# A change to a kernel

A Trainium2 kernel in raw Bass. Each change is traced through the code before it is run; then its result is given, and at the end why.

## The inputs

From the reference program:

~~~python
kernel_name = 'mk_decoder_preln_d1_seqx_r2_4d5424'
~~~

The reference program's inputs, by name, type and shape:

~~~text
x: float32 [4, 1024, 512]
ctx_1024: float32 [4, 64, 512]
L0_attn_W_qkv: float32 [512, 3072]
L0_attn_W_out: float32 [1024, 512]
L0_xattn_Wq: float32 [512, 512]
L0_xattn_Wk: float32 [512, 512]
L0_xattn_Wv: float32 [512, 512]
L0_xattn_Wo: float32 [512, 512]
L0_xattn_bo: float32 [512]
L0_xattn_Wbeta: float32 [16, 512]
L0_xattn_bbeta: float32 [16]
L0_xattn_Walpha: float32 [16, 512]
L0_xattn_balpha: float32 [16]
L0_xattn_gq: float32 [32]
L0_xattn_bq: float32 [32]
L0_xattn_gk: float32 [32]
L0_xattn_bk: float32 [32]
L0_ffn_router_w: float32 [512, 8]
L0_ffn_router_b: float32 [8]
L0_ffn_we_gate: float32 [8, 512, 512]
L0_ffn_we_up: float32 [8, 512, 512]
L0_ffn_we_down: float32 [8, 512, 512]
~~~

## The kernel

This version passes the check below. Parts that the changes do not touch are left out, as marked.

~~~python
from contextlib import ExitStack
import concourse.bass as bass
from concourse import mybir
import numpy as np
F32 = mybir.dt.float32
F32R = mybir.dt.float32r
BF16 = mybir.dt.bfloat16
I32 = mybir.dt.int32
U32 = mybir.dt.uint32
ALU = mybir.AluOpType
ACT = mybir.ActivationFunctionType
AXX = mybir.AxisListType.X
P = 128
B, T, D = 4, 1024, 512
TOK = B * T
NT = TOK // P
ET = D // P
H, HD = 16, 64
SCALE = HD ** -0.5
assert SCALE == 0.125
GH = 4
G = H // GH
QT = T // P
GW = 3 * GH * HD
WCOLS = ET * GW
XH, XD = 16, 32
# ... lines 27 to 35 stand in the diff
C_TOK, C_TOP, C_GAP = D, D + 1, D + 2
CREDIT = 2
MASKED = -1e30
def program(nc, io):
    dram = {}
    def scratch(name, shape, dt):
        dram[name] = nc.dram_tensor("scr_" + name, shape, dt).ap()
        return dram[name]
    scratch("xnT", (B, D, T), F32)
# ... lines 45 to 50 left out
    scratch("hs", (NE * REG + BLK, HW), F32)
    with ExitStack() as keep:
        scan = {
            "k2": keep.enter_context(nc.sbuf_tensor("scan_k", [P, TC, XD], F32)),
            "v2": keep.enter_context(nc.sbuf_tensor("scan_v", [P, TC, XD // 2], F32)),
            "ab": keep.enter_context(nc.sbuf_tensor("scan_ab", [P, 2, TC], F32)),
        }
        context_phase(nc, io, dram, scan)
# ... lines 59 to 66 stand in the diff
class Room:
    def __init__(self, nc, name):
        self.nc, self.name, self.ctx, self.sems = nc, name, ExitStack(), []
    def __enter__(self):
        return self
    def __exit__(self, *a):
# ... lines 73 to 76 left out
    def sb(self, name, shape, dt=F32):
        return self.ctx.enter_context(self.nc.sbuf_tensor(self.name + name, shape, dt))
    def ps(self, name, shape, dt=F32):
        return self.ctx.enter_context(self.nc.psum_tensor(self.name + name, shape, dt))
# ... lines 81 to 83 left out
def wait_alone(eng, sem, value, counter):
    eng.wait_ge(sem, value)
    eng.sem_inc(counter, 1)
class Chain:
    def __init__(self, eng, sem, base=0, counter=None):
        self.eng, self.sem, self.base, self.n, self.counter = eng, sem, base, 0, counter
    def do(self, ins):
        ins.then_inc(self.sem, 1)
        self.n += 1
        return self.n
    def sync(self):
        if self.counter is None:
            self.eng.wait_ge(self.sem, self.base + self.n)
        else:
            wait_alone(self.eng, self.sem, self.base + self.n, self.counter)
    def step(self, ins):
        self.do(ins)
        self.sync()
def context_phase(nc, io, dram, scan):
    with Room(nc, "c_") as rm:
# ... lines 104 to 119 left out
        ident = rm.sb("ident", [P, P])
# ... lines 121 to 124 left out
        st = rm.sb("st", [P, 6, XH])
        gt = rm.sb("gt", [P, CT, 2 * XH])
        gt2 = rm.sb("gt2", [P, CT, 2 * XH])
        pT = [rm.ps(f"pT{i}", [P, 512]) for i in range(2)]
        pK = rm.ps("pK", [P, 512])
        pV = rm.ps("pV", [P, 512])
        pG = rm.ps("pG", [P, 512])
        pX = [rm.ps(f"pX{i}", [P, 512]) for i in range(2)]
        s_any = rm.sem("any")
# ... lines 134 to 144 left out
        s_id = rm.sem("id")
# ... lines 146 to 149 left out
        s_mm = rm.sem("mm")
# ... lines 151 to 164 left out
        def _(sp):
# ... lines 166 to 175 left out
            for c in range(CT):
                rows = slice(c * P, (c + 1) * P)
# ... lines 178 to 182 left out
            for half in range(2):
                for b in range(B):
                    p0 = half * B * XH + b * XH
                    dst = slice(p0, p0 + XH)
                    rows = slice(b * TC, (b + 1) * TC)
# ... lines 188 to 198 left out
        def _(gp):
            gp.memset(eps[:, :], EPS).then_inc(s_eps, 1)
            def load(b, half):
                rows = io["x"][bass.ds(b * T + half * T // 2, T // 2), :]
# ... lines 203 to 223 left out
        def _(act):
            def norm_batch(b):
                def ln_scale(t):
                    act.wait_ge(s_mv, b * QT + t + 1)
                    act.activation(sd[:, t % 2:t % 2 + 1], mv[:, t % 2, 1:2], ACT.Sqrt, bias=eps[:, 0:1],
                                   scale=1.0).then_inc(s_sd, 1)
# ... lines 230 to 259 left out
        def _(pe):
            def norm_batch(b):
                for t in range(QT):
                    pe.wait_ge(s_xn, b * QT + t + 1)
                    pe.wait_ge(s_xs, b * QT + t - 2 + 1 + CREDIT)
                    for e in range(ET):
                        mm = pe.transpose(pX[t % 2][:, e * P:(e + 1) * P], xn[:, t % 2, e * P:(e + 1) * P],
# ... lines 267 to 271 left out
            for c in range(CT):
                for e in range(ET):
                    mm = pe.transpose(pT[c][:, e * P:(e + 1) * P], ctx[:, c, e * P:(e + 1) * P], ident[:, :])
                mm.then_inc(s_tr, 1)
            for c in range(CT):
# ... lines 277 to 281 left out
                for out, w, n in ((pK, wk, D), (pV, wv, D), (pG, wg, 2 * XH)):
                    for e in range(ET):
                        mm = pe.matmul(out[:, 0:n], ctxT[:, e, c * P:(c + 1) * P], w[:, e, :],
# ... lines 285 to 354 left out
def attention_phase(nc, io, dram, scan):
    with Room(nc, "a_") as rm:
# ... lines 357 to 359 left out
        raw = rm.sb("raw", [P, 2, T])
# ... lines 361 to 376 left out
        ident = rm.sb("ident", [P, P])
# ... lines 378 to 382 left out
        S = [rm.ps(f"S{i}", [P, T // (1 + i)]) for i in range(2)]
        PT = [rm.ps(f"PT{i}", [P, 512]) for i in range(2)]
        O = rm.ps("O", [P, 512])
# ... lines 386 to 388 left out
        s_tab = rm.sem("tab")
# ... lines 390 to 397 left out
        s_rm = rm.sem("rm")
# ... lines 399 to 404 left out
        s_nb = rm.sem("nb")
# ... lines 406 to 414 left out
        NG = B * G
        U = NG * GH * QT
# ... lines 417 to 420 left out
        TURN = (5, 6, 9, 10)
# ... lines 422 to 637 left out
        def _(pe):
# ... lines 639 to 685 left out
            def turn(u):
                qt = tile_of(u)
                k = pt_index(u)
                pe.wait_ge(s_exp, u + 1)
                for s in range(uses[u % QT]):
                    if k + s >= 2:
                        pe.wait_ge(s_ptlo, k + s - 1)
                    for kt in range(4 * s, min(qt + 1, 4 * s + 4)):
                        mm = pe.transpose(PT[(k + s) % 2][:, (kt % 4) * P:(kt % 4 + 1) * P],
                                          pb[u % 2][:, kt * P:(kt + 1) * P], ident[:, :])
                    mm.then_inc(s_ptfull, 1)
            def values(k):
# ... lines 698 to 705 left out
                for part, ready in ((0, s_pthi), (1, s_ptlo)):
                    pe.wait_ge(ready, done)
                    for kt in range(nk):
                        c0 = P if kt == nk - 1 else 0
                        mm = pe.matmul(O[:, c0:2 * P], v2[:, n % 2, kt, h, :, :].rearrange("p a d -> p (a d)"),
# ... lines 711 to 821 left out
        def _(dve):
# ... lines 823 to 828 left out
            def rope_mult(i, j):
                c, a = j // 2, j % 2
                z = ("q", i, j)
                first, second = (cos, sin) if a == 0 else (sin, cos)
# ... lines 833 to 892 left out
def memory_phase(nc, io, dram, route):
    with Room(nc, "m_") as rm:
# ... lines 895 to 914 left out
        hT = rm.sb("hT", [P, 2, ET, P])
# ... lines 916 to 919 left out
        bq = rm.sb("bq", [P, 1])
        ident = rm.sb("ident", [P, P])
        zero = rm.sb("zero", [P, BLK // P, HW])
        eps = rm.sb("eps", [P, 1])
        tri = rm.sb("tri", [P, P], BF16)
# ... lines 925 to 933 stand in the diff
        rs = rm.sb("rs", [P, 2])
        hs1 = rm.sb("hs1", [P, 2, XH])
        hs2 = rm.sb("hs2", [P, 2, XH])
        hs3 = rm.sb("hs3", [P, 2, XH])
        lg = rm.sb("lg", [P, NE])
# ... lines 939 to 943 left out
        cum = rm.sb("cum", [P, NE], BF16)
        pr = rm.sb("pr", [P, NE])
        junk = rm.sb("junk", [P, NE])
        pf = rm.sb("pf", [P, 2, 2])
        pi = rm.sb("pi", [P, QT, 2], I32)
# ... lines 949 to 955 stand in the diff
        names = (
            "any c pool w wh wl "
            "bd mwp mwh mwl "
            "attl0 attl1 xl0 xl1 "
            "an ahi alo A x2 x2b "
            "bn mv sd rs n2 hn "
            "T nhi nlo Q "
            "hmean qc sq hvar hsd hrs qn "
            "qf qhi qlo M x3 "
            "hT R rt dc ms rank cumd cnt pos "
# ... lines 966 to 973 left out
        CR = 2
# ... lines 975 to 992 left out
        done = {"n": "nlo", "q": "qf", "h": "hT"}
# ... lines 994 to 1000 left out
        def turned(kind, r, j):
            at, base = nth(turns, r, 3, kind, j)
            return base + at + 1 + CR
        order = [(k, i) for i in range(NT + LAG) for k in range(2) if 0 <= i - 2 * k < NT]
        def lnorm(r, i, k):
            at, base = nth(order, r, 2, k, i)
# ... lines 1007 to 1015 left out
        def _(sp):
# ... lines 1017 to 1029 left out
            def load_memory(b):
                for h in range(4):
                    src = dram["mem"][bass.ds(b, 1)].rearrange("o (q h) i j -> h (o i) q j", h=4)[h]
# ... lines 1033 to 1046 left out
            def step(r, i):
                if i == LAG and here(r, QT):
                    wait_alone(sp, s["mwp"], 4 * (r + 1) + CR, s["any"])
                    load_memory(r + 1)
                if here(r, i + 2):
                    load(r, i + 2)
                if here(r, i - 2):
                    t = r * QT + i - 2
                    wait_alone(sp, s["x3"], t + 1 + CR, s["any"])
                    sp.dma_start(io["out"][bass.ds(t * P, P), :], x3[:, i % 2, :]).then_inc(s[f"st3{i % 2}"], 16)
# ... lines 1057 to 1063 left out
            for e in range(NE):
                z = sp.value_load(route["tab"][0:1, 3, e:e + 1], min_val=0, max_val=(NE - 1) * REG + TOK)
                sp.dma_start(dram["hs"][bass.ds(z, BLK), :].rearrange("(a p) d -> p a d", p=P),
                             zero[:, :, :]).then_inc(s["zero"], 16)
            sp.dma_start(dram["hs"][NE * REG:NE * REG + BLK, :].rearrange("(a p) d -> p a d", p=P),
                         zero[:, :, :]).then_inc(s["zero"], 16)
            sp.wait_ge(s["zero"], 16 * (NE + 1))
        @block.gpsimd
        def _(gp):
            pool = Chain(gp, s["pool"])
            pool.do(gp.memset(bd[:, :, :], 0.0))
            pool.do(gp.memset(zero[:, :, :], 0.0))
            pool.do(gp.memset(eps[:, :], EPS))
# ... lines 1077 to 1083 stand in the diff
                                     base=-1, pattern=[[1, P]], channel_multiplier=-1))
            pool.step(gp.tensor_copy(itf[:, :], it[:, :]))
            pool.step(gp.tensor_copy(tok[:, :], itok[:, :]))
# ... lines 1087 to 1092 stand in the diff
            def att_scale(r, j):
                gp.wait_ge(s[f"attl{j % 2}"], 48 * (r * QT // 2 + j // 2 + 1))
                gp.tensor_tensor(att[:, j % 2, :, :], att[:, j % 2, :, :], rb[:, j % 2, :, :],
                                 ALU.mult).then_inc(s["an"], 1)
            def step(r, i):
                t = r * QT + i
                if here(r, i):
                    gp.wait_ge(s["x2"], t + 1 + CR)
                    if after(r, i, 4):
                        gp.wait_ge(s["x3"], t - 3 + CR)
                    gp.tensor_tensor(x2b[:, i % 4, :], x2[:, i % 2, :], bo[:, :], ALU.add).then_inc(s["x2b"], 1)
                if here(r, i - 1):
                    j = i - 1
                    gp.wait_ge(s["hrs"], t)
                    if after(r, j, 2):
                        gp.wait_ge(s["T"], turned("q", r, j - 2))
                    gp.tensor_tensor(qn[:, j % 2, :].rearrange("p (h j) -> p h j", h=XH),
                                     qc[:, j % 2, :].rearrange("p (h j) -> p h j", h=XH),
                                     hs3[:, j % 2, :].unsqueeze(2).broadcast_to([P, XH, XD]),
                                     ALU.mult).then_inc(s["qn"], 1)
                if here(r, i + 2):
                    att_scale(r, i + 2)
                if here(r, i - 4):
                    j = i - 4
                    wait_alone(gp, s["pos"], t - 4 + 1 + CR, s["any"])
                    for k in range(2):
                        gp.indirect_dma_start(dram["hs"][:, :],
                                              bass.IndirectOffsetOnAxis(ap=pi[:, j % QT, k:k + 1], axis=0),
                                              hn[:, j % QT, :], None).then_inc(s[f"sc{j % 4}"], 16)
                    if after(r, j, 2):
                        gp.wait_ge(s[f"sc{(j - 2) % 4}"], 32 * (r * QT // 4 + (j - 2) // 4 + 1))
                        gp.sem_inc(s["scd"], 1)
# ... lines 1125 to 1127 left out
            for k in range(4):
                gp.wait_ge(s[f"sc{k}"], 32 * NT // 4)
        @block.tensor
        def _(pe):
            pe.sem_inc(s["mwp"], CR)
# ... lines 1133 to 1139 stand in the diff
                return pe.matmul(out, lhs(1), rhs(0), start=False, stop=k == n - 1)
            def step(r, i):
                t = r * QT + i
                def turn(kind, lag, src, ready):
                    pe.wait_ge(s[ready], t - lag + 1)
                    wait_turn(pe, r, kind, i - lag)
                    for e in range(ET):
                        mm = pe.transpose(pT[slot(kind, r, i - lag)][:, e * P:(e + 1) * P],
                                          src[:, e * P:(e + 1) * P], ident[:, :])
                    mm.then_inc(s["T"], 1)
                def att_out(f0, f1):
                    for f in range(f0, f1):
                        mm = parts(pA[i % 2][:, :], lambda a: ap[:, i % 2, a, f, :],
# ... lines 1153 to 1156 left out
                if here(r, i):
                    pe.wait_ge(s["alo"], t + 1 + CR)
# ... lines 1159 to 1183 left out
                if here(r, i - 1):
                    pe.wait_ge(s["nlo"], t + CR)
                    pe.wait_ge(s["qc"], t - 1 + CR)
                    for e in range(ET):
                        mm = parts(pQ[:, :], lambda a: nT[:, (i - 1) % 2, a, e, :],
                                   lambda a: ww[:, a, (8 + e) * D:(9 + e) * D], e, ET)
                    mm.then_inc(s["Q"], 1)
                if here(r, i - 2):
# ... lines 1192 to 1195 left out
                    for e in range(ET):
                        mm = parts(pM[:, :], lambda a: qT[:, i % 2, a, e, :],
                                   lambda a: mw[:, a, e, :], e, ET)
                    mm.then_inc(s["M"], 1)
                if here(r, i - 3):
                    pe.wait_ge(s["hT"], t - 2 + CR)
                    pe.wait_ge(s["rt"], t - 3 + CR)
                    for e in range(ET):
                        mm = pe.matmul(pR[:, 0:NE], hT[:, (i - 3) % 2, e, :], rw[:, e, :],
                                       start=e == 0, stop=e == ET - 1)
                    mm.then_inc(s["R"], 1)
# ... lines 1207 to 1210 left out
        def _(act):
            act.sem_inc(s["qf"], CR)
            act.sem_inc(s["hT"], CR)
            act.sem_inc(s["ahi"], CR)
            act.wait_ge(s["w"], 64)
# ... lines 1216 to 1222 stand in the diff
                act.wait_ge(s["x2"], t - 1 + CR)
                act.activation(ap[:, j % 2, 0, :, :], att[:, j % 2, :, :], ACT.Copy).then_inc(s["ahi"], 1)
            def step(r, i):
                t = r * QT + i
                if here(r, i - 1):
                    act.wait_ge(s["T"], turned("n", r, i - 1))
                    act.wait_ge(s["qc"], t - 2 + CR)
                    act.activation(nT[:, (i - 1) % 2, 0, :, :],
                                   pT[slot("n", r, i - 1)][:, :].rearrange("p (e t) -> p e t", e=ET),
                                   ACT.Copy).then_inc(s["nhi"], 1)
                if here(r, i - 2):
                    act.wait_ge(s["T"], turned("q", r, i - 2))
                    if after(r, i - 2, 1):
                        act.wait_ge(s["qlo"], t - 2)
                    act.activation(qf[:, :], pT[slot("q", r, i - 2)][:, :], ACT.Identity, bias=bq[:, 0:1],
                                   scale=gq[:, 0:1]).then_inc(s["qf"], 1)
                    act.wait_ge(s["x3"], t - 3 + CR)
                    act.wait_ge(s["qf"], t - 1 + CR)
                    act.activation(qT[:, i % 2, 0, :, :], qf[:, :].rearrange("p (e t) -> p e t", e=ET),
                                   ACT.Copy).then_inc(s["qhi"], 1)
                if here(r, i + 1):
                    att_high(r, i + 1)
                if here(r, i):
                    act.wait_ge(s["mv"], lnorm(r, i, 0))
                    act.activation(sd[:, 0:1], mv[:, 0, 1:2], ACT.Sqrt, bias=eps[:, 0:1]).then_inc(s["sd"], 1)
                b = memory_of(r, i)
                if b is not None:
                    for q in range(4):
                        act.wait_ge(s["mwp"], 4 * b + q + 1 + CR)
                        act.activation(mw[:, 0, q, :], product_bank(i, q)[:, :], ACT.Copy).then_inc(s["mwh"], 1)
                if here(r, i - 3):
                    act.wait_ge(s["T"], turned("h", r, i - 3))
                    act.wait_ge(s["rt"], t - 4 + CR)
                    act.activation(hT[:, (i - 3) % 2, :, :],
                                   pT[slot("h", r, i - 3)][:, :].rearrange("p (e t) -> p e t", e=ET),
                                   ACT.Copy).then_inc(s["hT"], 1)
                if here(r, i - 1):
                    act.wait_ge(s["qc"], t + CR)
                    act.activation(sq[:, :], qc[:, (i - 1) % 2, :], ACT.Square).then_inc(s["sq"], 1)
                    act.wait_ge(s["hvar"], 2 * t)
                    act.activation(hs2[:, (i - 1) % 2, :], hs1[:, (i - 1) % 2, :], ACT.Sqrt, bias=eps[:, 0:1],
                                   scale=1.0 / XD).then_inc(s["hsd"], 1)
                if here(r, i - 2):
                    act.wait_ge(s["mv"], lnorm(r, i, 1))
                    act.activation(sd[:, 1:2], mv[:, 1, 1:2], ACT.Sqrt, bias=eps[:, 0:1]).then_inc(s["sd"], 1)
# ... lines 1268 to 1270 left out
        def _(dve):
            for k in ("x2", "x3", "alo", "nlo", "qc", "rt", "pos", "mwl"):
                dve.sem_inc(s[k], CR)
            dve.sem_inc(s["st30"], 16)
            dve.sem_inc(s["st31"], 16)
            for i in range(3):
                o = slice(i * WPIECE, (i + 1) * WPIECE)
# ... lines 1278 to 1284 stand in the diff
            def att_low(r, j):
                dve.wait_ge(s["ahi"], r * QT + j + 1 + CR)
                dve.tensor_tensor(ap[:, j % 2, 1, :, :], att[:, j % 2, :, :],
                                  ap[:, j % 2, 0, :, :].bitcast(F32), ALU.subtract).then_inc(s["alo"], 1)
            def norm(r, i, k, src, dst, sem):
                c = lnorm(r, i, k)
                dve.bn_stats(st[:, k, :], src).then_inc(s["bn"], 1)
                wait_alone(dve, s["bn"], c, s["any"])
                dve.bn_aggr(mv[:, k, :], st[:, k, :]).then_inc(s["mv"], 1)
# ... lines 1294 to 1296 left out
                dve.tensor_scalar(dst, src, mv[:, k, 0:1], rs[:, k:k + 1], ALU.subtract,
                                  ALU.mult).then_inc(s[sem], 1)
            def step(r, i):
                if here(r, i - 1):
                    j = i - 1
                    dve.wait_ge(s["nhi"], r * QT + j + 1)
                    dve.tensor_tensor(nT[:, j % 2, 1, :, :],
                                      pT[slot("n", r, j)][:, :].rearrange("p (e t) -> p e t", e=ET),
                                      nT[:, j % 2, 0, :, :].bitcast(F32), ALU.subtract).then_inc(s["nlo"], 1)
# ... lines 1306 to 1363 left out
                if here(r, i - 3):
# ... lines 1365 to 1379 left out
                    dve.tensor_scalar(m1[:, :], iota8[:, :], idx[:, j % 2, 0:1], None,
                                      ALU.is_equal).then_inc(s["dc"], 1)
# ... lines 1382 to 1385 left out
                if here(r, i - 4):
# ... lines 1387 to 1390 left out
                    dve.tensor_tensor(pr[:, :], pW[:, 0:NE], base[:, :], ALU.add).then_inc(s["cnt"], 1)
                    dve.tensor_tensor(cum[:, :], cum[:, :], msum[:, j % 2, :], ALU.add).then_inc(s["cumd"], 1)
                    dve.wait_ge(s["cnt"], u + 1)
                    for k in range(2):
                        if k:
                            dve.wait_ge(s["cnt"], u + 2)
                        dve.scalar_tensor_tensor(out=junk[:, :], in0=iota8[:, :], scalar=idx[:, j % 2, k:k + 1],
                                                 in1=pr[:, :], op0=ALU.is_equal, op1=ALU.mult,
                                                 accum_out=pf[:, j % 2, k:k + 1]).then_inc(s["cnt"], 1)
                    dve.wait_ge(s["cnt"], u + 3)
                    dve.wait_ge(s["cumd"], c)
                    dve.tensor_copy(pi[:, j % QT, :], pf[:, j % 2, :]).then_inc(s["pos"], 1)
                    dve.sem_inc(s["cnt"], 1)
            att_low(0, 0)
            sweep(dve, step)
# ... lines 1406 to 1415 stand in the diff
            E, before, t0, t1 = (tb[:, k, :] for k in range(4))
            ch.do(dve.memset(tb[:, 0:2, :], 0.0))
            ch.sync()
            for e in range(NE):
                ch.step(dve.tensor_scalar(t0, itf[:, :], end[:, e:e + 1], None, ALU.is_ge))
                ch.step(dve.tensor_tensor(E, E, t0, ALU.add))
                ch.step(dve.scalar_tensor_tensor(out=before, in0=t0, scalar=nb[:, e:e + 1], in1=before,
                                                 op0=ALU.mult, op1=ALU.add))
            ch.step(dve.tensor_tensor(before, itf[:, :], before, ALU.subtract))
            ch.step(dve.tensor_scalar(before, before, float(BLK), None, ALU.mult))
            ch.step(dve.tensor_scalar(t1, E, NE - 0.5, None, ALU.is_lt))
            ch.step(dve.tensor_tensor(before, before, t1, ALU.mult))
            ch.step(dve.scalar_tensor_tensor(out=t0, in0=E, scalar=float(REG), in1=before,
                                             op0=ALU.mult, op1=ALU.add))
            ch.step(dve.tensor_copy(route["tab"][:, 1, :], t0))
            ch.step(dve.tensor_scalar(route["expert"][:, :], E, NE - 1.0, None, ALU.min))
            ch.step(dve.tensor_copy(route["tab"][:, 0, :], route["expert"][:, :]))
            ch.step(dve.tensor_tensor(cnt[:, :], cnt[:, :], base[:, :], ALU.add))
            dve.tensor_copy(route["tab"][:, 3, 0:NE], cnt[:, :]).then_inc(s["fin"], 1)
def expert_phase(nc, io, dram, route):
    with Room(nc, "e_") as rm:
        WM = ET * D
        RT = BLK // P
        raw = rm.sb("raw", [P, 3, WM])
        w = rm.sb("w", [P, 3, 2, WM], F32R)
        rows = rm.sb("rows", [P, RT, HW])
        nxt = rm.sb("nxt", [P, RT, 4])
        side = rm.sb("side", [P, RT])
        arg = rm.sb("arg", [P, RT])
# ... lines 1445 to 1636 stand in the diff
    def rows(w):
        return w.reshape(-1, P, w.shape[1]).transpose(1, 0, 2).reshape(P, -1)
    a = {k: np.ascontiguousarray(v) for k, v in inputs.items()}
    q, k, v = np.split(a["L0_attn_W_qkv"], 3, axis=1)
    def two(w, i):
        return w.reshape(D, H, HD // 2, 2)[:, 2 * i:2 * i + 2].transpose(0, 3, 1, 2)
    wqk = [rows(np.concatenate([two(q, i), two(k, i)], axis=2).reshape(D, 2 * P)) for i in range(H // 2)]
    wvs = [rows(v[:, g * GH * HD:(g + 1) * GH * HD]) for g in range(G)]
    tail = np.concatenate([rows(a["L0_attn_W_out"]), rows(a["L0_xattn_Wq"].T)], axis=1)
    freqs = 1.0 / np.float32(10000.0) ** (np.arange(0, HD, 2, dtype=np.float32) / np.float32(HD))
    angles = (np.arange(T, dtype=np.float32)[:, None] * freqs.astype(np.float32)[None, :]).astype(np.float32)
    rot = np.tile(angles.T, (GH, 1))
# ... lines 1649 to 1664 left out
    io = {n[3:]: nc.dram_tensor(n, x.shape, mybir.dt.from_np(x.dtype), kind="ExternalInput").ap()
          for n, x in arrays.items()}
    io["out"] = nc.dram_tensor("out", (TOK + BLK, D), F32, kind="ExternalOutput").ap()
# ... lines 1668 to 1670 left out
~~~

## The check

Each version is built for the chip and then run in the instruction-level simulator with its race detector on. The run must end, and the outputs must be finite and agree with the reference within bounds. A version can fail by a data race, a semaphore race, a deadlock, NaN or inf, wrong values, a read of memory that it has not written, or a refusal by the build. The simulator fills memory that was never written with NaN and refuses most reads of bytes that still belong to an earlier tile.

## Change 1, to the kernel above

~~~diff
--- before.py
+++ after.py
@@ -27,9 +27,10 @@
 TC = 64
 CT = B * TC // P
 NE = 8
-BLK = 512
+BLK = 256
 REG = TOK + BLK
 NBLK = (2 * TOK) // BLK + NE - 1
+NTAB = NBLK + 3
 EPS = 1e-5
 EPS_NORM = 1e-12
 HW = D + 4
@@ -59,8 +60,8 @@
         attention_phase(nc, io, dram, scan)
     with ExitStack() as keep:
         route = {
-            "expert": keep.enter_context(nc.sbuf_tensor("expert", [P, 32], F32)),
-            "tab": keep.enter_context(nc.sbuf_tensor("tab", [P, 4, 32], I32)),
+            "expert": keep.enter_context(nc.sbuf_tensor("expert", [P, NTAB], F32)),
+            "tab": keep.enter_context(nc.sbuf_tensor("tab", [P, 4, NTAB], I32)),
         }
         memory_phase(nc, io, dram, route)
         expert_phase(nc, io, dram, route)
@@ -925,9 +926,11 @@
         ones = rm.sb("ones", [P, P], BF16)
         iota8 = rm.sb("iota8", [P, NE])
         base = rm.sb("base", [P, NE])
-        it = rm.sb("it", [P, 32], I32)
+        it = rm.sb("it", [P, NTAB], I32)
         itok = rm.sb("itok", [P, QT], I32)
-        itf = rm.sb("itf", [P, 32])
+        itf = rm.sb("itf", [P, NTAB])
+        thr = rm.sb("thr", [P, TOK // BLK])
+        over = rm.sb("over", [P, NE, TOK // BLK])
         st = rm.sb("st", [P, 2, 6])
         mv = rm.sb("mv", [P, 2, 2])
         sd = rm.sb("sd", [P, 2])
@@ -949,7 +952,7 @@
         cnt = rm.sb("cnt", [P, NE])
         nb = rm.sb("nb", [P, NE])
         end = rm.sb("end", [P, NE])
-        tb = rm.sb("tb", [P, 8, 32])
+        tb = rm.sb("tb", [P, 4, NTAB])
         pA = [rm.ps(f"A{i}", [P, 512]) for i in range(2)]
         pQ, pM, pR, pW = (rm.ps(n, [P, 512]) for n in "QMRW")
         pT = [rm.ps(f"T{i}", [P, 512]) for i in range(2)]
@@ -1077,7 +1080,7 @@
             pool.do(gp.memset(tri[:, :], 1.0))
             pool.do(gp.memset(ones[:, :], 1.0))
             pool.do(gp.memset(cum[:, :], 0.0))
-            pool.do(gp.iota(it[:, :], pattern=[[1, 32]], base=0, channel_multiplier=0))
+            pool.do(gp.iota(it[:, :], pattern=[[1, NTAB]], base=0, channel_multiplier=0))
             pool.do(gp.iota(itok[:, :], pattern=[[P, QT]], base=-QT * P, channel_multiplier=1))
             pool.sync()
             pool.do(gp.affine_select(out=tri[:, :], in_=tri[:, :], compare_op=ALU.is_ge, fill=0.0,
@@ -1087,6 +1090,7 @@
             pool.do(gp.tensor_scalar(zero[:, :, C_TOK:C_TOK + 1], tok[:, 0:BLK // P].unsqueeze(2),
                                      float(TOK + QT * P), None, ALU.add))
             pool.do(gp.tensor_copy(iota8[:, :], itf[:, 0:NE]))
+            pool.do(gp.tensor_scalar(thr[:, :], itf[:, 0:TOK // BLK], float(BLK), None, ALU.mult))
             pool.step(gp.tensor_scalar(base[:, :], itf[:, 0:NE], float(REG), None, ALU.mult))
             gp.wait_ge(s["c"], 16 * 7)
             gp.sem_inc(s["scd"], QT)
@@ -1133,7 +1137,7 @@
             pe.sem_inc(s["T"], CR)
             pe.wait_ge(s["wl"], 3)
             pe.wait_ge(s["c"], 16 * 7)
-            pe.wait_ge(s["pool"], 14)
+            pe.wait_ge(s["pool"], 15)
             def parts(out, lhs, rhs, k, n):
                 pe.matmul(out, lhs(0), rhs(0), start=k == 0, stop=False)
                 pe.matmul(out, lhs(0), rhs(1), start=False, stop=False)
@@ -1216,7 +1220,7 @@
             for i in range(3):
                 act.activation(ww[:, 0, i * WPIECE:(i + 1) * WPIECE], wraw[i], ACT.Copy).then_inc(s["wh"], 1)
             act.wait_ge(s["c"], 16 * 7)
-            act.wait_ge(s["pool"], 14)
+            act.wait_ge(s["pool"], 15)
             def att_high(r, j):
                 t = r * QT + j
                 act.wait_ge(s["an"], t + 1)
@@ -1278,7 +1282,7 @@
                 dve.wait_ge(s["wh"], i + 1)
                 dve.tensor_tensor(ww[:, 1, o], wraw[i], ww[:, 0, o].bitcast(F32),
                                   ALU.subtract).then_inc(s["wl"], 1)
-            dve.wait_ge(s["pool"], 14)
+            dve.wait_ge(s["pool"], 15)
             dve.wait_ge(s["wl"], 3)
             dve.tensor_copy(hn[:, :, D:HW], tok[:, :].unsqueeze(2).broadcast_to([P, QT, HW - D])).then_inc(s["aux"], 1)
             dve.wait_ge(s["c"], 16 * 7)
@@ -1406,10 +1410,9 @@
             ch = Chain(dve, s["tb"])
             dve.wait_ge(s["tot"], 1)
             ch.step(dve.tensor_copy(cnt[:, :], pW[:, 0:NE]))
-            ch.step(dve.tensor_scalar(nb[:, :], cnt[:, :], 0.0, None, ALU.is_gt))
-            for m in range(1, TOK // BLK):
-                ch.step(dve.scalar_tensor_tensor(out=nb[:, :], in0=cnt[:, :], scalar=float(m * BLK), in1=nb[:, :],
-                                                 op0=ALU.is_gt, op1=ALU.add))
+            ch.step(dve.tensor_tensor(over[:, :, :], cnt[:, :].unsqueeze(2).broadcast_to([P, NE, TOK // BLK]),
+                                      thr[:, :].unsqueeze(1).broadcast_to([P, NE, TOK // BLK]), ALU.is_gt))
+            ch.step(dve.tensor_reduce(nb[:, :], over[:, :, :], AXX, ALU.add))
             ch.step(dve.tensor_copy(end[:, 0:1], nb[:, 0:1]))
             for e in range(1, NE):
                 ch.step(dve.tensor_tensor(end[:, e:e + 1], end[:, e - 1:e], nb[:, e:e + 1], ALU.add))
@@ -1445,192 +1448,248 @@
         gate = rm.sb("gate", [P, RT])
         wt = rm.sb("wt", [P, RT])
         dest = rm.sb("dest", [P, RT], I32)
-        hT = rm.sb("hT", [P, 2, ET, BLK], F32R)
-        sil = rm.sb("sil", [P, 2, BLK])
-        a32 = rm.sb("a32", [P, 2, BLK])
-        aT = rm.sb("aT", [P, 2, ET, BLK], F32R)
+        hT = rm.sb("hT", [P, RT, 2, D], F32R)
+        sil = rm.sb("sil", [P, RT, D])
+        a32 = rm.sb("a32", [P, RT, D])
+        aT = rm.sb("aT", [P, RT, 2, D], F32R)
         y = rm.sb("y", [P, RT, D])
         ident = rm.sb("ident", [P, P])
+        part = rm.sb("part", [P, 1], I32)
+        partf = rm.sb("partf", [P, 1])
+        same = rm.sb("same", [P, NTAB])
+        first = rm.sb("first", [P, NTAB])
+        source = rm.sb("source", [P, 3, NTAB], I32)
+        ix = rm.sb("ix", [P, 3], I32)
         pT, pG, pU, pY = ([rm.ps(f"{n}{i}", [P, 512]) for i in range(2)] for n in "TGUY")
-        names = "any id rows rawg rawu rawd whi wlo T thi tlo G U sil mul ahi alo Y y st added nxt side arg gate wt".split()
+        names = ("any id rows raw0 raw1 raw2 whi0 whi1 whi2 wlo0 wlo1 wlo2 Th thi tlo Ta ahi alo G U sil mul "
+                 "Y y st0 st1 added nxt side arg gate wt part src ix").split()
         s = {k: rm.sem(k) for k in names}
+        CR = 2
+        HALF = WM // 2
+        SKIP = 1 << 16
         block = rm.ctx.enter_context(nc.Block())
         @block.sync
         def _(sp):
-            def entry(kind, j, top):
-                return sp.value_load(route["tab"][0:1, kind, bass.ds(j, 1)], min_val=0, max_val=top)
             def load_rows(j):
-                r = entry(1, j, NE * REG)
+                r = sp.value_load(route["tab"][0:1, 1, bass.ds(j, 1)], min_val=0, max_val=NE * REG)
                 sp.dma_start(rows[:, :, :], dram["hs"][bass.ds(r, BLK), :].rearrange("(t p) d -> p t d", p=P)
                              ).then_inc(s["rows"], 16)
-            def load_weight(k, e):
-                sp.dma_start(raw[:, k, :], io["we"][bass.ds(e, 1), k].rearrange("o p n -> (o p) n")
-                             ).then_inc(s[("rawg", "rawu", "rawd")[k]], 16)
             sp.dma_start(ident[:, :], io["ident"]).then_inc(s["id"], 16)
             load_rows(0)
-            e0 = entry(0, 0, NE - 1)
-            for k in range(3):
-                load_weight(k, e0)
             with sp.Fori(0, NBLK) as j:
-                e = entry(0, j + 1, NE - 1)
-                wait_alone(sp, s["tlo"], 4 * j + 4 + 2, s["any"])
+                wait_alone(sp, s["Th"], 2 * j + 2, s["any"])
+                wait_alone(sp, s["nxt"], j + 1, s["any"])
                 load_rows(j + 1)
-                for k in range(2):
-                    wait_alone(sp, s["wlo"], 3 * j + k + 1, s["any"])
-                    load_weight(k, e)
-                wait_alone(sp, s["wlo"], 3 * j + 3, s["any"])
-                load_weight(2, e)
-            for k in ("rows", "rawg", "rawu", "rawd"):
-                sp.wait_ge(s[k], 16 * (NBLK + 1))
+            sp.wait_ge(s["rows"], 16 * (NBLK + 1))
         @block.gpsimd
         def _(gp):
+            gp.iota(part[:, :], pattern=[[0, 1]], base=0, channel_multiplier=1).then_inc(s["part"], 1)
+            gp.wait_ge(s["part"], 1)
+            gp.tensor_copy(partf[:, :], part[:, :]).then_inc(s["part"], 1)
+            gp.wait_ge(s["src"], 7)
+            we = io["we"].rearrange("e k p n -> (e k p) n")
+            def point(j):
+                gp.tensor_copy(ix[:, :].unsqueeze(2), source[:, :, bass.ds(j, 1)]).then_inc(s["ix"], 1)
+            def fetch(k):
+                gp.indirect_dma_start(raw[:, k, :], None, we, bass.IndirectOffsetOnAxis(ap=ix[:, k:k + 1], axis=0),
+                                      bounds_check=NE * 3 * P - 1, oob_is_err=False).then_inc(s[f"raw{k}"], 16)
+            def add_rows(t):
+                gp.indirect_dma_start(io["out"][:, :],
+                                      bass.IndirectOffsetOnAxis(ap=dest[:, t:t + 1], axis=0),
+                                      y[:, t, :], None, compute_op=ALU.add).then_inc(s[f"st{t}"], 16)
+            point(0)
+            gp.wait_ge(s["ix"], 1)
+            for k in range(3):
+                fetch(k)
+            for k in range(3):
+                gp.wait_ge(s[f"raw{k}"], 16)
+            point(1)
+            gp.wait_ge(s["ix"], 2)
+            for k in range(2):
+                wait_alone(gp, s[f"wlo{k}"], 2, s["any"])
+                fetch(k)
             with gp.Fori(0, NBLK) as j:
-                for t in range(RT):
-                    wait_alone(gp, s["y"], 4 * j + t + 1 + 2, s["any"])
-                    gp.indirect_dma_start(io["out"][:, :],
-                                          bass.IndirectOffsetOnAxis(ap=dest[:, t:t + 1], axis=0),
-                                          y[:, t, :], None, compute_op=ALU.add).then_inc(s["st"], 16)
-                gp.wait_ge(s["st"], 16 * RT * j + 16 * RT)
+                wait_alone(gp, s["wlo2"], 2 * j + 2, s["any"])
+                fetch(2)
+                wait_alone(gp, s["y"], 2 * j + 1 + CR, s["any"])
+                add_rows(0)
+                wait_alone(gp, s["st0"], 16 * j + 16, s["any"])
+                for k in range(3):
+                    wait_alone(gp, s[f"raw{k}"], 16 * j + 32, s["any"])
+                point(j + 2)
+                wait_alone(gp, s["ix"], j + 3, s["any"])
+                for k in range(2):
+                    wait_alone(gp, s[f"wlo{k}"], 2 * j + 4, s["any"])
+                    fetch(k)
+                wait_alone(gp, s["y"], 2 * j + 2 + CR, s["any"])
+                add_rows(1)
+                gp.wait_ge(s["st1"], 16 * j + 16)
                 gp.sem_inc(s["added"], 1)
-        def split(eng, j, k, part):
-            if part == 0:
-                eng.wait_ge(s[("rawg", "rawu", "rawd")[k]], 16 * (j + 1))
-                eng.activation(w[:, k, 0, :], raw[:, k, :], ACT.Copy).then_inc(s["whi"], 1)
-            else:
-                eng.wait_ge(s["whi"], 3 * j + k + 1)
-                eng.tensor_tensor(w[:, k, 1, :], raw[:, k, :], w[:, k, 0, :].bitcast(F32),
-                                  ALU.subtract).then_inc(s["wlo"], 1)
+            for k in range(2):
+                gp.wait_ge(s[f"raw{k}"], 16 * (NBLK + 2))
+            gp.wait_ge(s["raw2"], 16 * (NBLK + 1))
         @block.tensor
         def _(pe):
             def parts(out, lhs, rhs, k):
                 pe.matmul(out, lhs(0), rhs(0), start=k == 0, stop=False)
                 pe.matmul(out, lhs(0), rhs(1), start=False, stop=False)
                 return pe.matmul(out, lhs(1), rhs(0), start=False, stop=k == ET - 1)
-            def turn(j, e):
+            def turn_rows(j, t):
                 pe.wait_ge(s["rows"], 16 * (j + 1))
-                pe.wait_ge(s["tlo"], 4 * j + e - 1 + 2)
-                for t in range(RT):
-                    mm = pe.transpose(pT[e % 2][:, t * P:(t + 1) * P], rows[:, t, e * P:(e + 1) * P],
-                                      ident[:, :])
-                mm.then_inc(s["T"], 1)
-            def down(t, f0, f1):
+                pe.wait_ge(s["tlo"], 2 * j + t + CR)
+                for e in range(ET):
+                    mm = pe.transpose(pT[1][:, e * P:(e + 1) * P], rows[:, t, e * P:(e + 1) * P], ident[:, :])
+                mm.then_inc(s["Th"], 1)
+            def turn_act(j, t):
+                pe.wait_ge(s["mul"], 2 * j + t + 1 + CR)
+                pe.wait_ge(s["alo"], 2 * j + t + CR)
+                for f in range(ET):
+                    mm = pe.transpose(pT[0][:, f * P:(f + 1) * P], a32[:, t, f * P:(f + 1) * P], ident[:, :])
+                mm.then_inc(s["Ta"], 1)
+            def product(j, k, out, t, sem):
+                if t == 0:
+                    pe.wait_ge(s[f"wlo{k}"], 2 * j + 2)
+                if k == 0:
+                    pe.wait_ge(s["tlo"], 2 * j + t + 1 + CR)
+                    pe.wait_ge(s["mul"], 2 * j + t - 1 + CR)
+                for e in range(ET):
+                    mm = parts(out[t][:, :], lambda a: hT[:, t, a, e * P:(e + 1) * P],
+                               lambda a: w[:, k, a, e * D:(e + 1) * D], e)
+                mm.then_inc(s[sem], 1)
+            def down(j, t, f0, f1):
+                if f0 == 0:
+                    pe.wait_ge(s["alo"], 2 * j + t + 1 + CR)
+                    pe.wait_ge(s["y"], 2 * j + t - 1 + CR)
+                    if t == 0:
+                        pe.wait_ge(s["wlo2"], 2 * j + 2)
                 for f in range(f0, f1):
-                    mm = parts(pY[t % 2][:, :], lambda a: aT[:, a, f, t * P:(t + 1) * P],
+                    mm = parts(pY[t][:, :], lambda a: aT[:, t, a, f * P:(f + 1) * P],
                                lambda a: w[:, 2, a, f * D:(f + 1) * D], f)
                 return mm
             pe.wait_ge(s["id"], 16)
-            for e in range(ET):
-                turn(0, e)
+            for t in range(RT):
+                turn_rows(0, t)
             with pe.Fori(0, NBLK) as j:
-                pe.wait_ge(s["tlo"], 4 * j + 4 + 2)
-                for f in range(ET):
-                    pe.wait_ge(s["mul"], 4 * j + f - 1 + 2)
-                    for k, out, sem in ((0, pG, "G"), (1, pU, "U")):
-                        if f == 0:
-                            pe.wait_ge(s["wlo"], 3 * j + k + 1)
-                        for e in range(ET):
-                            mm = parts(out[f % 2][:, :],
-                                       lambda a: w[:, k, a, e * D + f * P:e * D + (f + 1) * P],
-                                       lambda a: hT[:, a, e, :], e)
-                        mm.then_inc(s[sem], 1)
-                    if f in (1, 2):
-                        turn(j + 1, f - 1)
-                pe.wait_ge(s["alo"], 4 * j + 3)
-                pe.wait_ge(s["wlo"], 3 * j + 3)
-                for t in range(2):
-                    pe.wait_ge(s["y"], 4 * j + t - 1 + 2)
-                    down(t, 0, ET - 1)
-                pe.wait_ge(s["alo"], 4 * j + 4)
-                for t in range(2):
-                    down(t, ET - 1, ET).then_inc(s["Y"], 1)
-                for t in range(2, RT):
-                    turn(j + 1, t)
-                    pe.wait_ge(s["y"], 4 * j + t - 1 + 2)
-                    down(t, 0, ET).then_inc(s["Y"], 1)
+                product(j, 0, pG, 0, "G")
+                product(j, 1, pU, 0, "U")
+                product(j, 0, pG, 1, "G")
+                turn_act(j, 0)
+                product(j, 1, pU, 1, "U")
+                turn_rows(j + 1, 0)
+                down(j, 0, 0, 2)
+                turn_act(j, 1)
+                down(j, 0, 2, ET).then_inc(s["Y"], 1)
+                turn_rows(j + 1, 1)
+                down(j, 1, 0, ET).then_inc(s["Y"], 1)
         @block.scalar
         def _(act):
-            act.sem_inc(s["y"], 2)
-            def turn_high(j, e):
-                act.wait_ge(s["T"], 4 * j + e + 1)
-                act.activation(hT[:, 0, e, :], pT[e % 2][:, :], ACT.Copy).then_inc(s["thi"], 1)
+            act.sem_inc(s["y"], CR)
+            def turn_high(j, t):
+                act.wait_ge(s["Th"], 2 * j + t + 1)
+                act.wait_ge(s["U"], 2 * j + t - 1 + CR)
+                act.activation(hT[:, t, 0, :], pT[1][:, :], ACT.Copy).then_inc(s["thi"], 1)
+            def act_high(j, t):
+                act.wait_ge(s["Ta"], 2 * j + t + 1)
+                act.wait_ge(s["Y"], 2 * j + t - 1 + CR)
+                act.activation(aT[:, t, 0, :], pT[0][:, :], ACT.Copy).then_inc(s["ahi"], 1)
+            def weight_high(j, k, done):
+                act.wait_ge(s[f"raw{k}"], 16 * (j + 1))
+                act.wait_ge(s[done], 2 * j + CR)
+                act.activation(w[:, k, 0, :], raw[:, k, :], ACT.Copy).then_inc(s[f"whi{k}"], 1)
+            def silu(j, t):
+                act.wait_ge(s["G"], 2 * j + t + 1 + CR)
+                act.activation(sil[:, t, :], pG[t][:, :], ACT.Silu).then_inc(s["sil"], 1)
             def row_out(j, t):
-                act.wait_ge(s["Y"], 4 * j + t + 1 + 1)
-                act.activation(y[:, t, :], pY[t % 2][:, :], ACT.Copy, scale=wt[:, t:t + 1]).then_inc(s["y"], 1)
-            for e in range(ET):
-                turn_high(0, e)
-            split(act, 0, 0, 0)
-            split(act, 0, 1, 0)
+                act.wait_ge(s["Y"], 2 * j + t + 1 + CR)
+                act.wait_ge(s["added"], j + 1)
+                act.activation(y[:, t, :], pY[t][:, :], ACT.Copy, scale=wt[:, t:t + 1]).then_inc(s["y"], 1)
+            for t in range(RT):
+                turn_high(0, t)
+            weight_high(0, 0, "G")
+            weight_high(0, 1, "U")
             with act.Fori(0, NBLK) as j:
-                for f in range(ET):
-                    act.wait_ge(s["G"], 4 * j + f + 1)
-                    act.wait_ge(s["mul"], 4 * j + f - 1 + 2)
-                    act.activation(sil[:, f % 2, :], pG[f % 2][:, :], ACT.Silu).then_inc(s["sil"], 1)
-                    act.wait_ge(s["mul"], 4 * j + f + 1 + 2)
-                    act.activation(aT[:, 0, f, :], a32[:, f % 2, :], ACT.Copy).then_inc(s["ahi"], 1)
-                    if f == 1:
-                        act.wait_ge(s["Y"], 4 * j + 1)
-                        split(act, j, 2, 0)
-                        act.wait_ge(s["arg"], j + 1)
-                        act.activation(gate[:, :], arg[:, :], ACT.Tanh).then_inc(s["gate"], 1)
-                act.wait_ge(s["U"], 4 * j + 4)
+                weight_high(j, 2, "Y")
+                silu(j, 0)
+                silu(j, 1)
+                act_high(j, 0)
+                weight_high(j + 1, 0, "G")
                 turn_high(j + 1, 0)
+                act.wait_ge(s["arg"], j + 1)
+                act.activation(gate[:, :], arg[:, :], ACT.Tanh).then_inc(s["gate"], 1)
+                act_high(j, 1)
+                weight_high(j + 1, 1, "U")
+                act.wait_ge(s["wt"], j + 1)
+                row_out(j, 0)
                 turn_high(j + 1, 1)
-                split(act, j + 1, 0, 0)
-                act.wait_ge(s["wt"], j + 1)
-                for t in range(2):
-                    row_out(j, t)
-                    turn_high(j + 1, t + 2)
-                split(act, j + 1, 1, 0)
-                for t in range(2, RT):
-                    row_out(j, t)
+                row_out(j, 1)
         @block.vector
         def _(dve):
-            dve.sem_inc(s["tlo"], 2)
-            dve.sem_inc(s["mul"], 2)
+            for k in ("tlo", "mul", "alo", "G", "U", "Y"):
+                dve.sem_inc(s[k], CR)
             dve.sem_inc(s["added"], 1)
-            dve.sem_inc(s["Y"], 1)
-            def turn_low(j, e):
-                dve.wait_ge(s["thi"], 4 * j + e + 1)
-                dve.tensor_tensor(hT[:, 1, e, :], pT[e % 2][:, :], hT[:, 0, e, :].bitcast(F32),
+            def turn_low(j, t):
+                dve.wait_ge(s["thi"], 2 * j + t + 1)
+                dve.tensor_tensor(hT[:, t, 1, :], pT[1][:, :], hT[:, t, 0, :].bitcast(F32),
                                   ALU.subtract).then_inc(s["tlo"], 1)
+            def act_low(j, t):
+                dve.wait_ge(s["ahi"], 2 * j + t + 1)
+                dve.tensor_tensor(aT[:, t, 1, :], pT[0][:, :], aT[:, t, 0, :].bitcast(F32),
+                                  ALU.subtract).then_inc(s["alo"], 1)
+            def weight_low(j, k, h):
+                dve.wait_ge(s[f"whi{k}"], j + 1)
+                c = slice(h * HALF, (h + 1) * HALF)
+                dve.tensor_tensor(w[:, k, 1, c], raw[:, k, c], w[:, k, 0, c].bitcast(F32),
+                                  ALU.subtract).then_inc(s[f"wlo{k}"], 1)
+            def mult(j, t):
+                dve.wait_ge(s["U"], 2 * j + t + 1 + CR)
+                dve.wait_ge(s["sil"], 2 * j + t + 1)
+                dve.tensor_tensor(a32[:, t, :], pU[t][:, :], sil[:, t, :], ALU.mult).then_inc(s["mul"], 1)
             def keep_side(j):
                 dve.wait_ge(s["rows"], 16 * (j + 1))
                 dve.tensor_copy(nxt[:, :, :], rows[:, :, D:HW]).then_inc(s["nxt"], 1)
+            ch = Chain(dve, s["src"])
+            ch.do(dve.memset(same[:, 0:1], 0.0))
+            ch.step(dve.tensor_tensor(same[:, 1:NTAB], route["expert"][:, 1:NTAB], route["expert"][:, 0:NTAB - 1],
+                                      ALU.is_equal))
+            ch.step(dve.tensor_scalar(first[:, :], route["expert"][:, :], float(3 * P), None, ALU.mult))
+            ch.step(dve.scalar_tensor_tensor(out=first[:, :], in0=same[:, :], scalar=float(SKIP), in1=first[:, :],
+                                             op0=ALU.mult, op1=ALU.add))
+            dve.wait_ge(s["part"], 2)
+            for k in range(3):
+                dve.tensor_scalar(source[:, k, :], first[:, :], partf[:, 0:1], float(k * P), ALU.add,
+                                  ALU.add).then_inc(s["src"], 1)
             keep_side(0)
-            for e in range(ET):
-                turn_low(0, e)
-            split(dve, 0, 0, 1)
-            split(dve, 0, 1, 1)
+            for t in range(RT):
+                turn_low(0, t)
+            for k in range(2):
+                for h in range(2):
+                    weight_low(0, k, h)
             with dve.Fori(0, NBLK) as j:
-                for f in range(ET):
-                    dve.wait_ge(s["U"], 4 * j + f + 1)
-                    dve.wait_ge(s["sil"], 4 * j + f + 1)
-                    dve.tensor_tensor(a32[:, f % 2, :], pU[f % 2][:, :], sil[:, f % 2, :],
-                                      ALU.mult).then_inc(s["mul"], 1)
-                    dve.wait_ge(s["ahi"], 4 * j + f + 1)
-                    dve.tensor_tensor(aT[:, 1, f, :], a32[:, f % 2, :], aT[:, 0, f, :].bitcast(F32),
-                                      ALU.subtract).then_inc(s["alo"], 1)
-                    if f == 0:
-                        dve.wait_ge(s["added"], j + 1)
-                        dve.wait_ge(s["nxt"], j + 1)
-                        dve.tensor_copy(dest[:, :], nxt[:, :, 0]).then_inc(s["side"], 1)
-                        dve.tensor_tensor(side[:, :], nxt[:, :, 1],
-                                          route["expert"][:, bass.ds(j, 1)].broadcast_to([P, RT]),
-                                          ALU.is_equal).then_inc(s["side"], 1)
-                        dve.wait_ge(s["side"], 2 * j + 2)
-                        dve.scalar_tensor_tensor(out=arg[:, :], in0=side[:, :], scalar=-0.5, in1=nxt[:, :, 2],
-                                                 op0=ALU.add, op1=ALU.mult).then_inc(s["arg"], 1)
-                    if f == 1:
-                        split(dve, j, 2, 1)
+                for h in range(2):
+                    weight_low(j, 2, h)
+                mult(j, 0)
+                dve.wait_ge(s["added"], j + 1)
+                dve.wait_ge(s["nxt"], j + 1)
+                dve.tensor_copy(dest[:, :], nxt[:, :, 0]).then_inc(s["side"], 1)
+                dve.tensor_tensor(side[:, :], nxt[:, :, 1],
+                                  route["expert"][:, bass.ds(j, 1)].broadcast_to([P, RT]),
+                                  ALU.is_equal).then_inc(s["side"], 1)
+                dve.wait_ge(s["side"], 2 * j + 2)
+                dve.scalar_tensor_tensor(out=arg[:, :], in0=side[:, :], scalar=-0.5, in1=nxt[:, :, 2],
+                                         op0=ALU.add, op1=ALU.mult).then_inc(s["arg"], 1)
+                act_low(j, 0)
+                mult(j, 1)
+                dve.wait_ge(s["arg"], j + 1)
+                keep_side(j + 1)
+                weight_low(j + 1, 0, 0)
+                turn_low(j + 1, 0)
+                act_low(j, 1)
                 dve.wait_ge(s["gate"], j + 1)
                 dve.tensor_scalar(wt[:, :], gate[:, :], 0.5, 0.5, ALU.mult, ALU.add).then_inc(s["wt"], 1)
-                keep_side(j + 1)
-                for e in range(2):
-                    turn_low(j + 1, e)
-                split(dve, j + 1, 0, 1)
-                for e in range(2, ET):
-                    turn_low(j + 1, e)
-                split(dve, j + 1, 1, 1)
+                weight_low(j + 1, 0, 1)
+                for h in range(2):
+                    weight_low(j + 1, 1, h)
+                turn_low(j + 1, 1)
 def kernel(**inputs):
     import concourse.bacc as bacc
     from concourse.bass_utils import run_bass_kernel_spmd as run
~~~

### Trace

1. The hunks in order.
 - `BLK` 512→256. So `REG`=4352, `NBLK`=8192/256+7=39, new `NTAB`=42.
 - `expert`, `tab`, `it`, `itf` widen to 42. New `thr` [P,16] and `over` [P,8,16]. `tb` becomes [P,4,42].
 - `iota` width becomes 42, `thr` is one more pool op, and the `pool` waits go 14→15.
 - The `nb` loop becomes a compare plus `tensor_reduce`.
 - The expert phase is rewritten. Tokens go on partitions for G and U, `a32` is transposed on PE, weights come by gather through `source`/`ix`, and semaphores are per weight. The banks are still pT, pG, pU, pY, two each.

2. Space. In the memory phase `zero` drops from 4·516·4=8256 to 4128 bytes and `tb` from 1024 to 672. The growth is about 0.9 KB, so the net shrinks. The expert phase holds raw 24 KiB, w 48, hT and aT 8 each, rows, sil, a32 and y about 4 each, which is far below the limit. PSUM is 8 tiles of 2 KiB, 8 banks.

3. Is `thr` ready under count 15? `pool.do(thr)` comes before `pool.step(base)`, whose sync covers both. `itf` was written by an earlier `pool.step`. One added increment matches 15 on PE, ACT and DVE.

4. Is the block count the same? `over[e,m] = cnt > 256m` for m=0..15, summed, is ceil(cnt/256), with maximum 16 for 4096. The old code began with m=0 as `> 0.0`, which matches. Each op is a `ch.step`. The sum of ceilings is at most (8192+8·255)/256=39.97, so 39 blocks are enough. `tb` uses rows 0..3 only.

5. Padding. `zero` carries tokens TOK+0..255 and `out` has 4352 rows. 256 rows from `base+cnt` cover a ceiling overrun of at most 255. Any 128 consecutive padding rows name distinct tokens, so no add DMA repeats an index. The printed lines do not initialise the trash rows of `out`.

6. Gather index. `first` = 384·expert, and `source` = first + p + 128k. In `(e k p) n` row order that is the row that `io["we"][e,k]` used to supply. For a repeated expert 65536 is added, above `bounds_check`=3071, so the row is skipped and `raw` keeps the bytes. Does anything change `raw` in between? Only `fetch` writes it, and `same[0]`=0 forces the first load. All values stay below 2^24, so the fp32 path is exact. `src`: memset 1, steps 2, 3, 4, then three writes give 7, which `gp.wait_ge(s["src"], 7)` awaits. `part`=2 is awaited before `partf` is read.

7. Gather timing. Before loop trip j, `raw0` has had j+2 fetches and `raw2` j+1. After `fetch(2)` all three reach 16j+32, the awaited value, so `point(j+2)` overwrites `ix` only after its readers finished. `ix` count is 2+j+1=j+3. The largest column is 38+2=40 < 42. End totals: raw0 = 2+39 = 41 = NBLK+2, raw2 = 40 = NBLK+1. Can a fetch overwrite `raw` in use? Fetch for block j+2 waits `wlo0`≥2j+4, both halves of block j+1, each after `whi`. `fetch(2)` waits `wlo2`≥2j+2. Both close.

8. Layout. `hT[:, t, a, e*P:...]` is [128 features, 128 tokens] stationary and `w[:, k, a, e*D:...]` is [128, 512] moving, giving [tokens, 512], one bank. The transpose of `a32` chunk f gives [features, tokens], and `down` multiplies it by w2's chunk f. `pY` receives tokens by D as before. The split of `down(j,0)` around `turn_act(j,1)` is harmless, since that goes to pT[0], another bank.

9. PSUM reuse. With tile n=2j+t:
 - `turn_rows` waits `tlo`≥n+2, so all n earlier are consumed.
 - `turn_act` waits `alo`≥n+2, the same for pT[0].
 - `product` k=0 waits `mul`≥n-1+2, which includes (j-1,t). That `mult` also waited on `sil`, so pG and pU are both free.
 - `down` waits `y`≥n+1, which includes (j-1,t).

10. SBUF reuse.
 - `hT[t]`: `U`≥n-1+2 covers (j-1,t), and U follows G on PE, whose matmuls complete in order per the Trainium skill's TensorE page.
 - `aT[t]`: `Y` likewise.
 - `sil[t]`: the G wait implies `mul` of (j-1,t).
 - `a32[t]`: DVE waited `ahi(j-1,t)`, which followed `Ta`.
 - `w`: G, U or Y ≥ 2j+2 before `weight_high` of block j.
 - `y[t]` and `dest`: `added`≥j+1. `wt`: DVE passed the same wait.
 - `nxt`: `arg`≥j+1 precedes `keep_side(j+1)`, and `side`≥2j+2 precedes `arg`.
 - `rows`: SP waits `Th`≥2j+2 and `nxt`≥j+1, so transposes and the side copy of block j are finished.

11. Awaited semaphores with two sources: G, U, Y get 2 from DVE and the rest from PE, and `added` gets 1 from DVE. Could a PE increment meet a start-up wait? `weight_high(0,0,"G")` waits G≥2, but the first G product waits `wlo0`, which needs that ACT write. U with `wlo1` and Y with `wlo2` are the same. For `added` at j=0, the Pool increment needs `y`, which needs the ACT wait passed. At later waits DVE's start-up increments are already counted, and the rest come in order from one engine.

12. Deadlock, middle trip j=5. PE: G0, U0, G1, then `turn_act(5,0)` needs mul 13, given by DVE from U0 and sil0. DVE waits `added`≥6, i.e. Pool trip 4 done. That trip needs `wlo0`, `wlo1`≥12, which is block 5 split in DVE trip 4, and `y` of trip 4, from ACT trip 4. Neither needs DVE trip 5. ACT `weight_high(6,0)` needs raw0 at 112 = 7 fetches, the seventh in Pool trip 4. `weight_high(6,1)` is the same. PE `turn_rows(6,1)` needs `turn_low(6,0)`, then `turn_high(6,0)` needing U0 and Th: both earlier. `act_high(5,1)` needs Ta1, which needs `mul(5,1)` and `alo(5,0)`, which DVE gives before `W0lo`. `row_out(5,0)` needs Y0, then Pool trip 5 goes on. `wt` needs `gate`, which ACT issues before `act_high(5,1)`. No cycle appears.

13. Edges. First trip: `turn_high(0,1)` needs Th=2, which PE gives after `tlo`≥3, from `turn_low(0,0)`. Last trip j=38: rows of block 39 come from tab column 39, E=NE, the zero block at NE·REG, which was written. `weight_high(39,k)` needs 16·40 of raw0 and raw1; 41 fetches exist.

14. Adds into `out`. `add_rows(0)` is awaited by `st0`≥16j+16 and `add_rows(1)` by `st1` before the next, as the DMA page requires for accumulates on shared rows. A token's two experts therefore never overlap.

15. Weighing. No fault was met. The riskiest access is the skipped gather into `raw` beside the two-engine split; `wait_alone(gp, s[f"wlo{k}"], 2 * j + 4, ...)` closes it. What remains is the out-of-range skip form of the gather. The forecast is a pass.

Verdict before the run: it passes the check (chance of passing: 80 in 100).

### Result

The version passed the check. It also gave the right result on a Trainium2 chip.

## Why change 1 passed

A near version failed with a data race:

~~~text
RaceCondition: Single-core race (core 0)
WRITE(e_nxt) without proper synchronization with prior op READ(e_nxt) which is DVE instruction #3150, but this WRITE is only synchronized with DVE instructions through #3149.
Prior Instruction I-31063 : DVE TensorScalarPtr wait:S[e_side]>=R[DVE_tmp_31060] out=[dt.float32@e_arg_set:[[2, 128], [1, 2]]] in=[dt.float32@e_side_set:[[2, 128], [1, 2]], -0.5, dt.float32@e_nxt_set+2:[[8, 128], [4, 2]]] op0=AluOpType.add reverse0=False op1=AluOpType.mult reverse1=False apply_transpose=False is_tensor_scalar_addr=False is_scalar_tensor_tensor=True is_tensor_tensor_scan=False negate_second_output=False  update:S[e_arg]++1
[cut]
~~~

From that version to this one:

~~~diff
--- before.py
+++ after.py
@@ -1602,5 +1602,5 @@
             def row_out(j, t):
                 act.wait_ge(s["Y"], 2 * j + t + 1 + CR)
-                act.wait_ge(s[f"st{t}"], 16 * j + 16)
+                act.wait_ge(s["added"], j + 1)
                 act.activation(y[:, t, :], pY[t][:, :], ACT.Copy, scale=wt[:, t:t + 1]).then_inc(s["y"], 1)
             for t in range(RT):
@@ -1627,6 +1627,5 @@
             for k in ("tlo", "mul", "alo", "G", "U", "Y"):
                 dve.sem_inc(s[k], CR)
-            for t in range(RT):
-                dve.sem_inc(s[f"st{t}"], 16)
+            dve.sem_inc(s["added"], 1)
             def turn_low(j, t):
                 dve.wait_ge(s["thi"], 2 * j + t + 1)
@@ -1670,5 +1669,5 @@
                     weight_low(j, 2, h)
                 mult(j, 0)
-                dve.wait_ge(s["added"], j)
+                dve.wait_ge(s["added"], j + 1)
                 dve.wait_ge(s["nxt"], j + 1)
                 dve.tensor_copy(dest[:, :], nxt[:, :, 0]).then_inc(s["side"], 1)
@@ -1681,4 +1680,5 @@
                 act_low(j, 0)
                 mult(j, 1)
+                dve.wait_ge(s["arg"], j + 1)
                 keep_side(j + 1)
                 weight_low(j + 1, 0, 0)
~~~

`nxt` is one buffer without alternation. In each trip the `scalar_tensor_tensor` that makes `arg` reads `nxt[:, :, 2]`, and later in the same DVE trip `keep_side(j + 1)` overwrites all of `nxt`. This version puts `dve.wait_ge(s["arg"], j + 1)` between them. `arg` rises once per trip, so the wait passes only when trip j's read has completed. The two earlier reads, into `dest` and `side`, are covered by `dve.wait_ge(s["side"], 2 * j + 2)`.

The near version lacked the `arg` wait. Its message names the read as the instruction with `update:S[e_arg]++1`, DVE #3150, and says the write to `e_nxt` was synchronized only through #3149. The write is `keep_side(j + 1)`: it is the only write to `nxt` inside the loop, and `keep_side(0)` comes before any of these reads. DVE's next wait on work that follows that read is the `ahi` wait in `act_low(j, 1)`, since ACT issues `act_high(j, 1)` after its own `arg` wait; `dve.wait_ge(s["gate"], j + 1)` follows. Both come after `keep_side`, too late to help.

The deciding rule, as the message shows, is that program order on DVE does not count as ordering a write after an earlier read; a wait or an explicit drain must. The same diff also changes the `added` and `st` waits; the message does not speak to those.

The trace in hindsight. The forecast was right. Step 10 decided it: "`nxt`: `arg`≥j+1 precedes `keep_side(j+1)`, and `side`≥2j+2 precedes `arg`", the exact line whose absence raced. Step 15 ranked the gather into `raw` as riskiest; the near version's race was on `nxt` instead. Step 5 left the initialisation of the trash rows open, and step 15 the skip form of the gather. The passing simulator run and the right result on the chip settle these for the tested inputs. The bound of 39 blocks in step 4 rests on arithmetic, (8192+2040)/256=39.97, and holds for any split of the tokens over experts.

To carry over. When a rewritten loop refills a single-buffered tile on the engine that also reads it, check that a wait on the last reader's own semaphore or on work that follows that read, or an explicit drain, stands before the refill; a wait covering only the earlier readers leaves the race that the checker reports.
